# A change to a kernel

A Trainium2 kernel in Tile for eight cores. Each change is traced through the code before it is run; then its result is given, and at the end why.

## The reference

~~~python
import numpy as np
import jax
import jax.numpy as jnp
def _softmax(x, axis=-1):
    return jax.nn.softmax(x, axis=axis)
def _gelu(x):
    return jax.nn.gelu(x, approximate=True)
def _silu(x):
    return jax.nn.silu(x)
def _sigmoid(x):
    return jax.nn.sigmoid(x)
def _layernorm(x, axis=-1, eps=1e-05):
    m = jnp.mean(x, axis=axis, keepdims=True)
    v = jnp.var(x, axis=axis, keepdims=True)
    return (x - m) / jnp.sqrt(v + eps)
def _scatter_add(tgt, idx, src, axis=0):
    return tgt.at[idx].add(src)
def _segment_sum(src, seg, n):
    return jax.ops.segment_sum(src, seg, n)
kernel_name = 'mk_macaron_d1_jaxref_r8_2dbc9f'
def setup_float32(seed: int=0):
    np.random.seed(seed)
    _w = jnp.asarray
    def _L0_attn_setup():
        import jax, jax.numpy as jnp
        import numpy as np
        B, S, EMB = (2, 256, 512)
        NHEADS, KVHEADS, HEAD_D = (32, 8, 128)
        SPLITS = (NHEADS * HEAD_D, KVHEADS * HEAD_D, KVHEADS * HEAD_D)
        key = jax.random.key(0)
        k1, k2, k3 = jax.random.split(key, 3)
        q = jax.random.normal(k1, (B, S, EMB), dtype=jnp.float32)
        w_qkv = jax.random.normal(k2, (sum(SPLITS), EMB), dtype=jnp.float32) * 0.02
        w_dense = jax.random.normal(k3, (EMB, NHEADS * HEAD_D), dtype=jnp.float32) * 0.02
        return {'q': q, 'w_qkv': w_qkv, 'w_dense': w_dense}
    _L0_attn_in = _L0_attn_setup()
    def _L0_ffn_setup():
        import jax, jax.numpy as jnp
        import numpy as np
        HIDDEN = 512
        MOE_INTER = 128
        SHARED_INTER = 512
        NUM_EXPERTS = 16
        TOP_K = 2
        def _moe_forward(x, gate_w, w_gate_up, w_down, shared_w_gate_up, shared_w_down):
            orig_shape = x.shape
            x2 = x.reshape(-1, orig_shape[-1])
            gu_s = x2 @ shared_w_gate_up.T
            g_s, u_s = jnp.split(gu_s, 2, axis=-1)
            shared_out = jax.nn.silu(g_s) * u_s @ shared_w_down.T
            logits = x2 @ gate_w.T
            probs = jax.nn.softmax(logits, axis=-1)
            topk_vals, topk_idx = jax.lax.top_k(probs, TOP_K)
            topk_vals = topk_vals / jnp.sum(topk_vals, axis=-1, keepdims=True)
            combine = jnp.sum(jax.nn.one_hot(topk_idx, NUM_EXPERTS, dtype=x2.dtype) * topk_vals[..., None], axis=1)
            gu = jnp.einsum('th,eih->eti', x2, w_gate_up)
            g, u = jnp.split(gu, 2, axis=-1)
            act = jax.nn.silu(g) * u
            out_e = jnp.einsum('eti,ehi->eth', act, w_down)
            moe_out = jnp.einsum('eth,te->th', out_e, combine)
            return (moe_out + shared_out).reshape(orig_shape)
        key = jax.random.key(0)
        ks = jax.random.split(key, 6)
        s = 0.02
        hidden_states = jax.random.normal(ks[0], (2, 256, HIDDEN), dtype=jnp.float32)
        gate_w = jax.random.normal(ks[1], (NUM_EXPERTS, HIDDEN), dtype=jnp.float32) * s
        w_gate_up = jax.random.normal(ks[2], (NUM_EXPERTS, 2 * MOE_INTER, HIDDEN), dtype=jnp.float32) * s
        w_down = jax.random.normal(ks[3], (NUM_EXPERTS, HIDDEN, MOE_INTER), dtype=jnp.float32) * s
        shared_w_gate_up = jax.random.normal(ks[4], (2 * SHARED_INTER, HIDDEN), dtype=jnp.float32) * s
        shared_w_down = jax.random.normal(ks[5], (HIDDEN, SHARED_INTER), dtype=jnp.float32) * s
        return {'hidden_states': hidden_states, 'gate_w': gate_w, 'w_gate_up': w_gate_up, 'w_down': w_down, 'shared_w_gate_up': shared_w_gate_up, 'shared_w_down': shared_w_down}
    _L0_ffn_in = _L0_ffn_setup()
    _d = {'L0_attn_q': _L0_attn_in['q'], 'L0_attn_w_qkv': _L0_attn_in['w_qkv'], 'L0_attn_w_dense': _L0_attn_in['w_dense'], 'L0_ffn_gate_w': _L0_ffn_in['gate_w'], 'L0_ffn_w_gate_up': _L0_ffn_in['w_gate_up'], 'L0_ffn_w_down': _L0_ffn_in['w_down'], 'L0_ffn_shared_w_gate_up': _L0_ffn_in['shared_w_gate_up'], 'L0_ffn_shared_w_down': _L0_ffn_in['shared_w_down']}
    _x0 = _d['L0_attn_q']
    _d['L0_attn_q'] = jax.random.normal(jax.random.fold_in(jax.random.key(0), 1), (2, 512, 512), dtype=_x0.dtype)
    del _x0
    return _d
def reference_float32(L0_attn_q, L0_attn_w_qkv, L0_attn_w_dense, L0_ffn_gate_w, L0_ffn_w_gate_up, L0_ffn_w_down, L0_ffn_shared_w_gate_up, L0_ffn_shared_w_down):
    def _L0_attn_ref(q, w_qkv, w_dense):
        import jax, jax.numpy as jnp
        import numpy as np
        B, S, EMB = (2, 256, 512)
        NHEADS, KVHEADS, HEAD_D = (32, 8, 128)
        SPLITS = (NHEADS * HEAD_D, KVHEADS * HEAD_D, KVHEADS * HEAD_D)
        Bq, Sq, _ = q.shape
        qkv = q @ w_qkv.T
        qs, ks, vs = jnp.split(qkv, np.cumsum(SPLITS)[:-1], axis=-1)
        G = NHEADS // KVHEADS
        qh = qs.reshape(Bq, Sq, KVHEADS, G, HEAD_D)
        kh = ks.reshape(Bq, Sq, KVHEADS, HEAD_D)
        vh = vs.reshape(Bq, Sq, KVHEADS, HEAD_D)
        scale = 1.0 / jnp.sqrt(jnp.float32(HEAD_D))
        scores = jnp.einsum('bskgd,btkd->bkgst', qh, kh) * scale
        causal = jnp.tril(jnp.ones((Sq, Sq), dtype=bool))
        scores = jnp.where(causal, scores, jnp.finfo(scores.dtype).min)
        probs = jax.nn.softmax(scores, axis=-1)
        attn = jnp.einsum('bkgst,btkd->bskgd', probs, vh)
        attn = attn.reshape(Bq, Sq, NHEADS * HEAD_D)
        return attn @ w_dense.T
    def _L0_ffn_ref(hidden_states, gate_w, w_gate_up, w_down, shared_w_gate_up, shared_w_down):
        import jax, jax.numpy as jnp
        import numpy as np
        HIDDEN = 512
        MOE_INTER = 128
        SHARED_INTER = 512
        NUM_EXPERTS = 16
        TOP_K = 2
        def _moe_forward(x, gate_w, w_gate_up, w_down, shared_w_gate_up, shared_w_down):
            orig_shape = x.shape
            x2 = x.reshape(-1, orig_shape[-1])
            gu_s = x2 @ shared_w_gate_up.T
            g_s, u_s = jnp.split(gu_s, 2, axis=-1)
            shared_out = jax.nn.silu(g_s) * u_s @ shared_w_down.T
            logits = x2 @ gate_w.T
            probs = jax.nn.softmax(logits, axis=-1)
            topk_vals, topk_idx = jax.lax.top_k(probs, TOP_K)
            topk_vals = topk_vals / jnp.sum(topk_vals, axis=-1, keepdims=True)
            combine = jnp.sum(jax.nn.one_hot(topk_idx, NUM_EXPERTS, dtype=x2.dtype) * topk_vals[..., None], axis=1)
            gu = jnp.einsum('th,eih->eti', x2, w_gate_up)
            g, u = jnp.split(gu, 2, axis=-1)
            act = jax.nn.silu(g) * u
            out_e = jnp.einsum('eti,ehi->eth', act, w_down)
            moe_out = jnp.einsum('eth,te->th', out_e, combine)
            return (moe_out + shared_out).reshape(orig_shape)
        return _moe_forward(hidden_states, gate_w, w_gate_up, w_down, shared_w_gate_up, shared_w_down)
    x = L0_attn_q
    x = x + 0.5 * _L0_ffn_ref(_layernorm(x, axis=-1), L0_ffn_gate_w, L0_ffn_w_gate_up, L0_ffn_w_down, L0_ffn_shared_w_gate_up, L0_ffn_shared_w_down)
    x = x + _L0_attn_ref(_layernorm(x, axis=-1), L0_attn_w_qkv, L0_attn_w_dense)
    x = x + 0.5 * _L0_ffn_ref(_layernorm(x, axis=-1), L0_ffn_gate_w, L0_ffn_w_gate_up, L0_ffn_w_down, L0_ffn_shared_w_gate_up, L0_ffn_shared_w_down)
    return x
_drawn_inputs = setup_float32
def setup_float32(seed=0):
    import zlib
    import numpy as np
    out = dict(_drawn_inputs(seed))
    spreads = {}
    factors = {'L0_ffn_gate_w': 3.481, 'L0_ffn_w_gate_up': 3.236, 'L0_ffn_w_down': 3.238}
    for name, (base, spread) in spreads.items():
        noise = np.random.default_rng([zlib.crc32(name.encode()), seed]).standard_normal(out[name].shape)
        drawn = base * np.exp(spread * noise) if base else spread * noise
        out[name] = jnp.asarray(drawn.astype(out[name].dtype))
    for name, factor in factors.items():
        out[name] = (out[name] * factor).astype(out[name].dtype)
    return out
def setup_inputs():
    return {k: jnp.asarray(v).astype(jnp.bfloat16) for k, v in setup_float32(0).items()}
def reference(**inputs):
    out = reference_float32(**{k: v.astype(jnp.float32) for k, v in inputs.items()})
    return jax.tree.map(lambda v: v.astype(jnp.bfloat16), out)
~~~

## The kernel

This version passes the check below. Parts that the changes do not touch are left out, as marked.

~~~python
from concourse import mybir
import concourse.bass as bass
from concourse.masks import make_identity, make_causal_mask
BF = mybir.dt.bfloat16
F32 = mybir.dt.float32
AF = mybir.ActivationFunctionType
ALU = mybir.AluOpType
AX = mybir.AxisListType
EIGHT = ("core_a", "core_b", "hbm")
def input_shard_spec():
    return {
        "L0_attn_q": (None, EIGHT, None),
# ... lines 13 to 22 left out
class Scheduler:
# ... lines 24 to 33 left out
    def op(self, costs, fn, r=(), w=(), use=(), new=(), xfer=None, table=None):
        o = Op()
        o.costs, o.fn, o.reads, o.writes, o.new = costs, fn, list(r), list(w), list(new)
        o.uses = list(use) + [key for _, key in o.new]
        o.xfer, o.table, o.group = xfer, table, self.group
        o.lat = None if xfer is None else self.PRE + xfer + self.POST
        o.idx = len(self.ops)
        for tag, key in o.new:
            self.tag_of[key] = tag
        for key in o.uses:
            self.users.setdefault(key, []).append(o)
        o.preds = []
        for key in o.reads:
            o.preds += self.writer[key]
        for key in o.writes:
            self.writer.setdefault(key, []).append(o)
        for key in use:
            first = self.users[key][0]
            if first is not o:
                o.preds.append(first)
        o.preds = list({id(p): p for p in o.preds}.values())
        self.ops.append(o)
        return o
# ... lines 57 to 62 left out
    def levels(self):
        for o in self.ops:
            o.succs = []
        for o in self.ops:
            for p in o.preds:
                p.succs.append(o)
        for o in reversed(self.ops):
            best = 0.0
            if o.xfer is not None:
                o.lat = self.PRE + o.xfer + self.POST
# ... lines 73 to 79 stand in the diff
        table = None
        slot_free = {tag: [(0.0, i) for i in range(n)] for tag, n in self.slots.items()}
        slot_held = {}
        left = {key: len(u) for key, u in self.users.items()}
        waiting = [len(o.preds) for o in ops]
        ready = [o for o in ops if not o.preds]
        arrive = [0.0] * len(ops)
        order = []
        while ready:
            best = []
            for o in ready:
                t_slot = 0.0
                ok = True
                for tag, _ in o.new:
# ... lines 94 to 100 left out
                pick = None
                for eng, cost in o.costs.items():
                    t = max(free.get(eng, 0.0), t_slot)
                    for p in o.preds:
                        t = max(t, p.lat if p.xfer is not None else p.end + self.latency(p, p.eng, eng))
                    if eng == "S" and o.table and table not in o.table:
                        cost += self.TABLE
                    if pick is None or t + cost < pick[0]:
                        pick = (t + cost, t, eng)
# ... lines 110 to 112 left out
            _, o, pick = max((b for b in best if b[0] <= t0 + 0.06), key=lambda b: (prio(b[1]), -b[1].idx))
# ... lines 114 to 121 left out
            order.append(o)
            o.where = {}
            for tag, key in o.new:
                slot = min(slot_free[tag])
                slot_free[tag].remove(slot)
                slot_held[key] = [0.0, slot[1]]
                o.where[key] = slot[1]
            for key in o.uses:
                slot_held[key][0] = max(slot_held[key][0], o.end)
                left[key] -= 1
                if left[key] == 0:
                    slot_free[self.tag_of[key]].append(tuple(slot_held[key]))
            for s in o.succs:
                waiting[s.idx] -= 1
                if waiting[s.idx] == 0:
                    ready.append(s)
        assert len(order) == len(ops)
        order.sort(key=lambda o: o.start)
        return order, max(o.end for o in order)
def c_pe(*cols):
    return {"PE": sum(max(c, 64) for c in cols) / 1950.0 + 0.003 * len(cols)}
def c_v(n):
    return n / 960.0 + 0.065
def c_v2(n):
    return n / 1920.0 + 0.065
def c_s(n):
# ... lines 148 to 157 stand in the diff
class Kernel:
    def __init__(self, tc, ins, outs):
        self.tc, self.nc, self.ins, self.out = tc, tc.nc, ins, outs[0]
        self.S = Scheduler(SLOTS)
        self.T = {}
        self.n = 0
    def const(self, name, shape, dt):
        self.T[name] = self.cp.tile(shape, dt, name=name)
        return self.T[name]
    def take(self, tag, key, slot):
        shape, dt, pool = {
            "sc": ([128, 512], F32, self.ps),
            "mm": ([128, 512], F32, self.ps),
            "tp": ([128, 1024], BF, self.ps),
            "ex": ([128, 512], F32, self.ps),
            "sg": ([128, 512], F32, self.wk),
# ... lines 174 to 179 stand in the diff
    def op(self, costs, fn, r=(), w=(), use=(), new=(), xfer=None, table=None):
        def emit(o):
            for tag, key in new:
                if key not in self.T:
                    self.take(tag, key, o.where[key])
            fn(o.eng)
        return self.S.op(costs, emit, r, w, use, new, xfer, table)
    def copy(self, eng, out, in_):
        if eng == "V":
            self.nc.vector.tensor_copy(out, in_)
        elif eng == "P":
            self.nc.gpsimd.tensor_copy(out, in_)
        else:
            self.nc.scalar.copy(out, in_)
    def buffers(self):
# ... lines 195 to 247 stand in the diff
        nc, ins = self.nc, self.ins
        T = self.T
        x = ins["L0_attn_q"]
        gu = ins["L0_ffn_w_gate_up"].rearrange("e (m p) h -> p (e m) h", p=128)
        sgu = ins["L0_ffn_shared_w_gate_up"]
        wq = ins["L0_attn_w_qkv"]
        wd = ins["L0_ffn_w_down"]
        dma = nc.sync.dma_start
        self.const("x", [128, 512], BF)
        self.const("g_n", [16, 512], BF)
        self.const("gu_n", [128, 4, 512], BF)
        self.const("sgu_n", [128, 512], BF)
        self.const("dn_n", [128, 2, 4, 128], BF)
        self.const("sd_n", [128, 4, 64], BF)
        self.const("xr", [128, 2, 256], BF)
        self.const("qkv_n", [128, 6, 512], BF)
        self.const("wd_n", [128, 4, 512], BF)
# ... lines 265 to 269 left out
        self.load("g_n", lambda: dma(out=T["g_n"][:], in_=ins["L0_ffn_gate_w"][:, :]), 16384)
# ... lines 271 to 288 left out
    def attention_loads(self):
        nc, ins, T = self.nc, self.ins, self.T
# ... lines 291 to 296 left out
        self.op({"P": 0.2}, hold, r=[("X", ("ag0", 0))], w=["hold"])
        for key, lo, n in (("k", 4096, 128), ("v", 5120, 128), ("q", 0, 512)):
            m = {"q": 0, "k": 4, "v": 5}[key]
            def fn(lo=lo, n=n, m=m):
                dma(
                    out=T["qkv_n"][:, m : m + n // 128, :],
                    in_=wq[bass.ds(self.pid * n + lo, n), :].rearrange("(n p) h -> p n h", p=128),
                )
            self.load((key, "w_n"), fn, n * 1024, r=["hold"])
        self.load(
            "wd_n",
            lambda: dma(out=T["wd_n"][:], in_=ins["L0_attn_w_dense"].rearrange("(j p) c -> p j c", p=128)),
            524288,
            r=["hold"],
        )
    def identity(self):
        nc, T = self.nc, self.T
        self.const("ident", [128, 128], BF)
        self.const("mhalf", [128, 1], F32)
        def ident(eng):
            make_identity(nc, T["ident"][:])
            nc.gpsimd.memset(T["mhalf"][:], -0.5)
        self.op({"P": 0.7}, ident, w=["ident", "mhalf"])
    def constants(self):
# ... lines 321 to 327 stand in the diff
            self.const(f"act2{b}", [128, 512], BF)
# ... lines 329 to 346 stand in the diff
        def vec_consts(eng):
            nc.vector.tensor_scalar(T["identh"][:], T["ident"][:], 0.5, None, op0=ALU.mult)
            nc.vector.tensor_copy(T["identf"][:], T["ident"][:])
            pairs = lambda key: T[key][:].rearrange("p (w g) -> p w g", g=2)
# ... lines 351 to 365 stand in the diff
        fillers = []
        last = 0.0
        for i, o in enumerate(pe):
            gap = o.start - last
            if gap > 0.25 and last > 3.0:
                for q in pe[i:]:
                    if q.new and q.slot_at <= last:
                        break
                else:
                    q = None
                n = int((gap - 0.1) / 0.07)
                if q is not None:
                    fillers.append((last, q, n))
            last = o.end
        def fill(q, n):
            tag, key = q.new[0]
            if key not in T:
                self.take(tag, key, q.where[key])
            bank = T[key][:].bitcast(F32) if tag == "tp" else T[key][:]
            for _ in range(n):
                nc.tensor.matmul(bank[:, 0:128], lhsT=T["ident"][:], rhs=T["ident"][:], start=True, stop=True)
        todo = [(o.start, 1, lambda o=o: o.fn(o)) for o in order]
        todo += [(t, 0, lambda q=q, n=n: fill(q, n)) for t, q, n in fillers]
        todo.sort(key=lambda x: x[:2])
        for _, _, fn in todo:
            fn()
    def transposes(self, key, r, blocks, out, cols, cost_scale=1.0):
        nc, T = self.nc, self.T
        tp = ("tp", key)
# ... lines 395 to 398 left out
                nc.tensor.transpose(t[0:m, i * 128 : i * 128 + n], blk, T["ident"][0:n, 0:n])
        self.op(c_pe(*[128] * cols), pe, r=list(r) + ["ident"], w=[tp], new=[("tp", tp)])
        self.op(
# ... lines 402 to 405 left out
            use=[tp],
        )
    def ffn_tiles(self):
        for name, shape in (
            ("guT", [128, 4, 512]), ("sguT", [128, 4, 128]), ("dnT", [128, 2, 512]), ("sdT", [128, 512]), ("gT", [128, 4, 16]),
        ):
            self.const(name, shape, BF)
    def ffn_weights(self):
        T = self.T
        def rows(dst, src_key, src, m, key):
# ... lines 416 to 422 left out
        self.rows = rows
# ... lines 424 to 441 left out
    def attention_weights(self):
        T = self.T
        self.const("qkvT", [128, 4, 768], BF)
        self.const("wdT", [128, 4, 512], BF)
        for m in (4, 0, 5, 1, 2, 3):
            src = {4: "k", 5: "v"}.get(m, "q")
# ... lines 448 to 456 left out
    def first_norm(self):
        nc, T = self.nc, self.T
        for name, shape, dt in (
            ("st0", [128, 6], F32), ("mv0", [128, 2], F32), ("rstd0", [128, 1], F32), ("xn0", [128, 512], BF),
            ("ag0_src", [128, 2, 4, 64], BF), ("xT", [128, 4, 128], BF), ("ve0", [128, 1], F32),
        ):
# ... lines 463 to 482 left out
        tp = ("tp", "first")
# ... lines 484 to 500 left out
    def first_route(self):
        nc, T = self.nc, self.T
# ... lines 503 to 516 left out
        ex = ("ex", "first")
        def pe(eng):
            lg = T[ex]
            for kk in range(4):
                nc.tensor.matmul(lg[:, 0:16], lhsT=T["xT"][:, kk, :], rhs=T["gT"][:, kk, :], start=kk == 0, stop=kk == 3)
            for kk in range(4):
                nc.tensor.matmul(lg[:, 16:32], lhsT=T["ones"][:], rhs=T["gT"][:, kk, :], start=kk == 0, stop=kk == 3)
        self.op(c_pe(*[64] * 8), pe, r=["xT", "gT", "ones"], w=["lg0"], new=[("ex", ex)])
        for name, shape in (("gsum", [128, 16]), ("l0", [128, 16])):
            self.const(name, shape, F32)
        def logits(eng):
            nc.vector.tensor_copy(T["gsum"][:], T[ex][:, 16:32])
            self.logits("l0", 128, T[ex][:, 0:16], T["mv0"][:, 0:1], T["rstd0"][:])
# ... lines 530 to 536 stand in the diff
        out = T[dst][0:n, :]
        nc.vector.scalar_tensor_tensor(
            out=out, in0=T["gsum"][0:n, :], scalar=mean, in1=raw, op0=ALU.mult, op1=ALU.subtract, reverse1=True
        )
        nc.vector.tensor_scalar(out, out, rstd, None, op0=ALU.mult)
    def route(self, name, ex, logits, r, n):
# ... lines 543 to 549 stand in the diff
        def top(eng):
            nc.vector.max(t("m8")[0:n, :], logits())
            nc.vector.tensor_scalar(
                t("nmid")[0:n, :], t("m8")[0:n, 0:1], t("m8")[0:n, 1:2], -0.5, op0=ALU.add, op1=ALU.mult
            )
            nc.vector.tensor_scalar(t("msk")[0:n, :], logits(), t("m8")[0:n, 1:2], 0.5, op0=ALU.is_ge, op1=ALU.mult)
        self.op({"V": 0.6}, top, r=r, w=[("top", name)], use=[ex])
        self.op(
            {"S": 0.15},
            lambda eng: nc.scalar.activation(t("th")[0:n, :], logits(), AF.Tanh, bias=t("nmid")[0:n, :]),
            r=[("top", name)],
            w=[("th", name)],
# ... lines 562 to 610 stand in the diff
            if e < 2:
                self.op(
                    c_pe(*[512] * 4), lambda eng, g=g, e=e: proj(eng, g, "guT", e * 256), r=[xkey, ("guT", 2 * e)], w=[g],
                    new=[("sc", g)],
                )
                self.op(
                    c_pe(*[512] * 4), lambda eng, u=u, e=e: proj(eng, u, "guT", e * 256 + 128), r=[xkey, ("guT", 2 * e + 1), g],
# ... lines 618 to 630 stand in the diff
                self.op(
# ... lines 632 to 641 stand in the diff
                    c_pe(*[512] * 4), lambda eng, g=g: proj(eng, g, "sguT", 0), r=[xkey, "sguT"], w=[g], new=[("sc", g)]
                )
                self.op(
                    {"S": c_s(512)},
                    lambda eng, g=g, sg=sg: nc.scalar.activation(T[sg][0:64, :], T[g][0:64, :], AF.Silu),
                    r=[g], w=[sg], use=[g], new=[("sg", sg)], table=("silu",),
                )
                self.op(
                    {"V": c_v(512)},
                    lambda eng, g=g, sg=sg: nc.vector.tensor_mul(
                        *self.by_tile(s, b, T[f"act2{b}"][0:64, :], T[g][64:128, :], T[sg][0:64, :])
                    ),
                    r=[sg, ("act2", b)] + ([("ffn_done", 0, b)] if s else []), w=[a], use=[g, sg],
# ... lines 655 to 662 left out
        self.project_out(0 if s == 0 else 2, b, down, 3, acts + [("dnT", 0), ("dnT", 1), "sdT"], acts[:2])
        self.S.writer.setdefault(("ffn_done", s, b), []).extend(self.S.writer[("src", 0 if s == 0 else 2, b)])
    def project_out(self, r, b, mm, n, reads, use):
        nc, T = self.nc, self.T
        src = self.sources[r, b]
        for t in range(4):
            o = ("o", r, b, t)
            self.op(c_pe(*[512] * n), lambda eng, o=o, t=t: mm(eng, o, t), r=reads, w=[o], use=use, new=[("mm", o)])
            self.op(
                {"V": c_v(512), "S": c_s(512)},
# ... lines 673 to 719 stand in the diff
        n = f"_{r}_{b}"
        acc = lambda: T["xs" + n][:]
        self.const("xs" + n, [128, 256], F32)
# ... lines 723 to 732 stand in the diff
            ("xn", [128, 256], BF), ("hi", [128, 4, 64], BF), ("xhi", [128, 256], BF), ("xlo", [128, 256], BF),
        ):
            self.const(nm + n, shape, dt)
        t = lambda nm: T[nm + n]
        self.op({"V": 0.42}, lambda eng: nc.vector.bn_stats(t("st")[:], acc()), r=[("acc", r, b)], w=[("st", r, b)])
        def swap(eng):
            nc.tensor.matmul(T[ex][:, 256:262], lhsT=T["identf"][:], rhs=t("st")[:], start=True, stop=True)
            nc.tensor.matmul(T[ex][:, 262:268], lhsT=T["swapf"][:], rhs=t("st")[:], start=True, stop=True)
        self.op({"PE": 0.06}, swap, r=[("st", r, b), "vconst"], w=[("pr", r, b)], new=[("ex", ex)])
        def var(eng):
            nc.vector.bn_aggr(t("mv")[:], T[ex][:, 256:268])
            nc.vector.tensor_scalar(t("ve")[:], t("mv")[:, 1:2], 1e-5, None, op0=ALU.add)
        self.op({"V": 0.33}, var, r=[("pr", r, b)], w=[("ve", r, b)], use=[ex])
        self.op(
            {"P": 0.5},
# ... lines 748 to 750 left out
        self.op(
            {"V": 0.36},
            lambda eng: nc.vector.tensor_scalar(
                t("xn")[:], acc(), t("mv")[:, 0:1], t("mv")[:, 1:2], op0=ALU.subtract, op1=ALU.mult
# ... lines 755 to 757 left out
        region = lambda: T[ex][:, 384:512].bitcast(BF)
# ... lines 759 to 763 left out
        self.op(c_pe(128, 128), turn, r=[("xn", r, b)], w=[("t", r, b)], use=[ex])
# ... lines 765 to 767 left out
            {"V": 0.27}, lambda eng: nc.vector.tensor_copy(by_col(t("hi")[:]), by_row(region())), r=[("t", r, b)],
# ... lines 769 to 778 left out
            {"V": c_v(256)}, lambda eng: nc.vector.tensor_sub(t("xlo")[:], acc(), t("xhi")[:]), r=[("xhi", r, b)],
# ... lines 780 to 783 left out
    def second_route(self, b, ex, by_row, by_col):
        nc, T = self.nc, self.T
        n = f"_1_{b}"
        t = lambda nm: T[nm + n]
        tp = ("tp", "res", b)
        for nm, shape, dt in (("xp", [128, 2, 4, 64], BF), ("l", [64, 16], F32)):
            self.const(nm + n, shape, dt)
        def turn(eng):
            for x, nm in enumerate(("xhi", "xlo")):
                for c in range(2):
                    lo = x * 256 + c * 128
                    nc.tensor.transpose(T[tp][:, lo : lo + 128], t(nm)[:, c * 128 : c * 128 + 128], T["ident"][:])
        self.op(c_pe(*[128] * 4), turn, r=[("xhi", 1, b), ("xlo", 1, b)], w=[tp], new=[("tp", tp)])
        for x in range(2):
            self.op(
                {"V": c_v2(256), "S": c_s(256)},
                lambda eng, x=x: self.copy(
                    eng, by_col(t("xp")[:, x, :, :]), by_row(T[tp][:, x * 256 : x * 256 + 256])
                ),
                r=[tp], w=[("xp", b)], use=[tp],
            )
        def pe(eng):
            for i in range(8):
                nc.tensor.matmul(
                    T[ex][0:64, 272:288], lhsT=t("xp")[:, i // 4, i % 4, :], rhs=T["gT"][:, i % 4, :], start=i == 0, stop=i == 7
                )
        self.op({"PE": 0.5}, pe, r=[("xp", b), "gT"], w=[("lg", b)], use=[ex])
        self.op(
            {"PE": 0.05},
            lambda eng: nc.tensor.matmul(
                T[ex][0:64, 288:290], lhsT=T["evenf"][:], rhs=t("mv")[:], start=True, stop=True
            ),
            r=[("rstd", 1, b)], w=[("mv64", b)], use=[ex],
        )
        self.op(
            {"V": 0.4},
            lambda eng: self.logits("l" + n, 64, T[ex][0:64, 272:288], T[ex][0:64, 288:289], T[ex][0:64, 289:290]),
# ... lines 821 to 827 stand in the diff
        xa = lambda: X["ag", 0, b]
        for nm, shape in (("qkT", [128, 5, 512]), ("v", [128, 4, 128]), ("attnT", [128, 4, 512])):
            self.const(f"{nm}{b}", shape, BF)
        for nm in ("nmax", "ssum", "rsum"):
            self.const(f"{nm}{b}", [128, 4, 4, 1], F32)
        qkT, v, attnT, nmax, ssum, rsum = [T[f"{nm}{b}"] for nm in ("qkT", "v", "attnT", "nmax", "ssum", "rsum")]
        for m in (4, 0, 1, 5, 2, 3):
            o = ("qkv", b, m)
            if m == 5:
# ... lines 837 to 843 left out
                self.op(c_pe(*[128] * 16), pe, r=[xkey, ("qkvT", m)], w=[o], new=[("mm", o)])
# ... lines 845 to 866 left out
        for st in range(4):
            pT = ("pT", b, st)
            w = (st + 1) * 128
            per = 512 // w if st < 2 else 1
            for h0 in range(0, 4, per):
                heads = list(range(h0, h0 + per))
                sc, p = ("s", b, st, h0), ("p", b, st, h0)
# ... lines 874 to 882 left out
                self.op(
                    c_pe(*[w, 128] * per), scores, r=[("qkvo", b, 4), "mask"] + [("qkvo", b, h) for h in heads], w=[sc],
                    new=[("sc", sc)],
                )
                view = lambda key, w=w, per=per: T[key][:, 0 : per * w].rearrange("p (h w) -> p h w", h=per)
                self.op(
                    {"V": c_v(per * w)},
                    lambda eng, sc=sc, view=view, st=st, h0=h0, per=per: nc.vector.tensor_reduce(
# ... lines 891 to 899 left out
                for i in range(per):
                    self.op(
                        {"S": c_s(w) + 0.1}, lambda eng, i=i, exps=exps: exps(eng, i=i), r=[("max",) + sc], w=[("e",) + sc],
                        use=[sc] + ([p] if i else []), new=[("p", p)] if i == 0 else [], table=("exp",),
# ... lines 904 to 917 left out
            for h0, nh in [(0, 4)] if st < 2 else [(0, 2), (2, 2)]:
                tp = ("tp", b, st, h0)
# ... lines 920 to 930 left out
                self.op(
                    c_pe(*[128] * (nh * blk)), turn, r=[("pn", "s", b, st, g) for g in ps_], w=[tp],
                    use=[("p", b, st, g) for g in ps_], new=[("tp", tp)],
# ... lines 934 to 940 left out
                self.op(
                    {"V": c_v2(nh * blk * 128), "S": c_s(nh * blk * 128)}, back, r=[tp], w=[("pTw", b, st)],
                    use=[tp] + ([pT] if h0 else []), new=[] if h0 else [("pT", pT)],
# ... lines 944 to 963 left out
    def build(self):
# ... lines 965 to 973 left out
        for b in range(2):
            self.S.group = ("ffn0", b)
            self.ffn(0, b)
            self.after(0, b)
            self.S.group = ("attn", b)
            self.attention(b)
            self.after(1, b)
            self.S.group = ("ffn1", b)
            self.ffn(1, b)
            self.output(b)
        self.S.levels()
        order, _ = self.S.run(lambda o: o.level + BIAS.get(o.group, 0.0))
        self.keep_warm(order)
def kernel(tc, ins, outs):
    k = Kernel(tc, ins, outs)
    with (
        tc.sbuf_pool(name="const", bufs=1) as cp,
        tc.sbuf_pool(name="wk", bufs=2) as wk,
        tc.psum_pool(name="ps", bufs=2) as ps,
    ):
# ... lines 994 to 1001 stand in the diff
~~~

## The check

Each version is built for the chip and then run in the instruction-level simulator with its race detector on. The run must end, and the outputs must be finite and agree with the reference within bounds. A version can fail by a data race, a semaphore race, a deadlock, NaN or inf, wrong values, a read of memory that it has not written, or a refusal by the build. The simulator fills memory that was never written with NaN and refuses most reads of bytes that still belong to an earlier tile. Tile gives a tile its slot at its first write; tiles of one tag take their slots in the order in which the code first writes them, while other ready work may be reordered; a deadlock over slots is found when the kernel is built.

## Change 1, to the kernel above

~~~diff
--- before.py
+++ after.py
@@ -73,7 +73,7 @@
             e = min(o.costs, key=o.costs.get)
             for s in o.succs:
                 best = max(best, s.level + self.latency(o, e, min(s.costs, key=s.costs.get)))
-            o.level = best + o.costs[e]
+            o.level = best + o.costs[e] if e != "D" or o.succs == [] else 1e3 - o.idx
     def run(self, prio):
         ops = self.ops
         free = {}
@@ -148,10 +148,8 @@
     return n / 1200.0 + 0.055
 SLOTS = {
     "sc": 3, "mm": 2, "tp": 2, "ex": 1,
-    "sg": 3, "t1": 3, "act": 3, "p": 6, "pT": 3,
+    "sg": 3, "t1": 3, "act": 3, "p": 6, "pT": 3, "cb": 2,
 }
-def halves(r, b):
-    return ((0, 64), (1, 64)) if (r, b) == (2, 1) else ((0, 128),)
 BIAS = {
     ("ffn0", 0): 3.4, ("ffn0", 1): 0.0, ("attn", 0): -1.7, ("attn", 1): -7.9, ("ffn1", 0): -8.4, ("ffn1", 1): -6.9,
 }
@@ -174,6 +172,7 @@
             "t1": ([128, 512], F32, self.wk),
             "act": ([128, 512], BF, self.wk),
             "p": ([128, 512], BF, self.wk),
+            "cb": ([128, 2, 512], F32, self.wk),
             "pT": ([128, 4, 4, 128], BF, self.wk),
         }[tag]
         self.T[key] = pool.tile(shape, dt, name=f"{tag}{slot}", bufs=1)
@@ -195,53 +194,58 @@
         shapes = {}
         for b in range(2):
             shapes["ag0", b] = [128, 4, 512]
-        shapes["c0"] = [128, 2, 512]
+        shapes["c0",] = [1, 2048]
         for b in range(2):
-            shapes["c1", b] = [128, 512]
+            shapes["c1", b] = [1, 1024]
             for r in range(3):
-                for h, rows in halves(r, b):
-                    shapes["rs", r, b, h] = [rows, 8, 256] if r == 2 else [128, 256]
+                if (r, b) != (2, 1):
+                    shapes["rs", r, b] = [128, 256]
             for r in range(2):
                 shapes["ag", r, b] = [128, 4, 512]
-            for h, rows in halves(2, b):
-                shapes["ag", 2, b, h] = [rows, 8, 256]
+        shapes["ag", 2, 0] = [128, 8, 256]
+        for q in range(4):
+            shapes["part", q] = [128, 512]
         self.X = {}
         for key, shape in shapes.items():
-            name = "x_" + "_".join(str(c) for c in (key if isinstance(key, tuple) else (key,)))
-            self.X[key] = self.cp.tile(shape, BF, name=name)
-        self.slot = {key: i for i, key in enumerate(shapes)}
-        self.signal = {(r, b): len(shapes) + 2 * r + b for r in range(2) for b in range(2)}
+            self.X[key] = self.cp.tile(shape, F32 if key[0] in ("c0", "c1") else BF, name="x_" + "_".join(map(str, key)))[:]
+        rows = self.cp.tile([128, 8, 512], BF, name="x_rows")
+        for q in range(4):
+            self.X["rows", q] = rows[q * 32 : q * 32 + 16]
+        self.slot = {key: i for i, key in enumerate(self.X)}
+        self.signal = {}
+        for r in range(3):
+            for b in range(2):
+                self.signal[r, b] = len(self.X) + len(self.signal)
         self.sources = {}
         for r in range(3):
             for b in range(2):
-                self.sources[r, b] = self.cp.tile([128, 4, 512], BF, name=f"src{r}{b}")
-        return [self.landing(key) for key in shapes]
-    def landing(self, key):
-        return self.X[key][0:32] if key == "c0" or key[0] == "c1" else self.X[key][:]
+                if r == 2:
+                    self.sources[r, b] = self.sources[0, b]
+                else:
+                    self.sources[r, b] = self.cp.tile([128, 4, 512], BF, name=f"src{r}{b}")
+        return list(self.X.values())
     def transfer(self, key):
-        if key == "c0" or key[0] == "c1":
-            return 0.18
-        return 0.728 if key in (("rs", 2, 1, 0), ("rs", 2, 1, 1), ("ag", 2, 1, 0), ("ag", 2, 1, 1)) else 1.456
+        return {"c0": 0.18, "c1": 0.09, "part": 0.364, "rows": 0.364}.get(key[0], 1.456)
     def send(self, key, src, r, dst=None, **pattern):
         def fn(eng):
-            buf = self.landing(key)
+            buf = self.X[key]
             sem = self.cc.sems[self.slot[key]]
             inc = self.cc.remote_dma_broadcast_einops(dst(buf) if dst else buf, src(), remote_sem=sem, **pattern)
             self.cc.wait_inc(sem, inc, acquire=[buf])
         self.op({"P": 0.1}, fn, r=r, w=[("X", key)], xfer=self.transfer(key))
     def send_sum(self, r, b):
-        src, dst = self.sources[r, b], self.X["rs", r, b, 0]
+        src, dst = self.sources[r, b], self.X["rs", r, b]
         def ready(eng):
             signal = self.cc.sems[self.signal[r, b]]
             inst = self.cc.remote_sem_update_broadcast(signal, release_for_reading=[src[:]])
             self.cc.wait_inc(signal, inst.ins.remote_sem_inc(), block_collective=True, acquire=[])
-            sem = self.cc.sems[self.slot["rs", r, b, 0]]
+            sem = self.cc.sems[self.slot["rs", r, b]]
             inc = self.cc.remote_dma_broadcast_einops(
-                dst[:], src[:].rearrange("p t h -> p (t h)"), remote_sem=sem, reduce="R (S p) (q f) -> S (p q) f",
+                dst, src[:].rearrange("p t h -> p (t h)"), remote_sem=sem, reduce="R (S p) (q f) -> S (p q) f",
                 sizes=dict(p=16, q=8), op=ALU.add,
             )
-            self.cc.wait_inc(sem, inc, acquire=[dst[:]], acquire_for_writing=[src[:]])
-        self.op({"P": 0.6}, ready, r=[("src", r, b)], w=[("X", ("rs", r, b, 0))], xfer=2.913)
+            self.cc.wait_inc(sem, inc, acquire=[dst], acquire_for_writing=[src[:]])
+        self.op({"P": 0.6}, ready, r=[("src", r, b)], w=[("X", ("rs", r, b))], xfer=2.913)
     def load(self, key, fn, nbytes, r=()):
         self.op({"D": nbytes / 330e3 + 0.02}, lambda eng: fn(), r=r, w=[key])
     def loads(self):
@@ -321,7 +325,7 @@
         nc, T = self.nc, self.T
         for name, shape, dt in (
             ("identh", [128, 128], BF), ("ones", [128, 128], BF), ("mask", [128, 128], BF), ("identf", [128, 128], F32),
-            ("swapf", [128, 128], F32), ("evenf", [128, 64], F32), ("sel", [128, 2, 128], BF), ("id2", [32, 16], BF),
+            ("swapf", [128, 128], F32), ("evenf", [128, 64], F32), ("zero", [128, 16], BF), ("blocks", [128, 16], BF),
         ):
             self.const(name, shape, dt)
         for b in range(2):
@@ -329,18 +333,10 @@
         def fill(key, ap, value, n, r=("ag0_src",)):
             self.op({"P": n / 1150.0 + 0.03}, lambda eng: nc.gpsimd.memset(ap(), value), r=r, w=[key])
         self.op({"V": 0.14}, lambda eng: nc.vector.memset(T["ones"][:], 1.0), w=["ones"])
-        fill("sel0", lambda: T["sel"][:], 0.0, 256)
-        zeros = []
-        for key, ap in [(("c0", b), self.X["c0"][:, b, :]) for b in range(2)] + [
-            (("c1", b), self.X["c1", b][:]) for b in range(2)
-        ]:
-            for lo, hi in ((32, 64), (64, 128)):
-                zeros.append((("cz", key), lambda ap=ap, lo=lo, hi=hi: ap[lo:hi, :]))
+        fill("zero", lambda: T["zero"][:], 0.0, 16)
         for b in range(2):
             fill(("act2", b), lambda b=b: T[f"act2{b}"][64:128, :], 0.0, 512)
         fill("sdT", lambda: T["sdT"][64:128, :], 0.0, 512)
-        for key, ap in zeros:
-            fill(key, ap, 0.0, 512)
         self.op(
             {"P": 0.4}, lambda eng: make_causal_mask(nc, T["mask"][:], mask_val=-1e30), r=["ag0_src"], w=["mask"]
         )
@@ -351,15 +347,10 @@
             for g in range(2):
                 nc.vector.tensor_copy(pairs("swapf")[:, :, g], pairs("ident")[:, :, 1 - g])
             nc.vector.tensor_copy(T["evenf"][:], pairs("ident")[:, :, 0])
-            nc.vector.tensor_add(T["id2"][:], T["ident"][0:32, 0:16], T["ident"][0:32, 16:32])
-        self.op({"V": 1.0}, vec_consts, r=["ident", "ag0_src"], w=["vconst"])
-        def sel(eng):
-            vpid = nc.vector.partition_id()
-            for e in range(2):
-                nc.vector.tensor_copy(
-                    T["sel"][0:32, e, :], T["id2"][:, bass.ds(vpid * 2 + e, 1)].to_broadcast([32, 128])
-                )
-        self.op({"V": 0.6}, sel, r=["vconst", "sel0"], w=["sel"])
+            nc.vector.tensor_reduce(
+                T["blocks"][:], T["identh"][:].rearrange("k (r p) -> k p r", p=16), axis=AX.X, op=ALU.max
+            )
+        self.op({"V": 1.1}, vec_consts, r=["ident", "ag0_src"], w=["vconst"])
     def keep_warm(self, order):
         nc, T = self.nc, self.T
         pe = [o for o in order if o.eng == "PE"]
@@ -530,7 +521,8 @@
         self.op({"V": 0.7}, logits, r=["lg0", "rstd0", "st0"], w=["logits0", "gsum"], use=[ex])
         self.route("0", ex, lambda: T["l0"][:], ["logits0"], 128)
         self.send(
-            "c0", lambda: T["cT0"][:].rearrange("p (b t) -> p b t", b=2), [("cT", "0")], repeat="R p b t -> S p b (R t)"
+            ("c0",), lambda: T["cT0"][:].rearrange("p (b t) -> p b t", b=2), [("cT", "0")],
+            rearrange="R (S e) b t -> S (b e R t)", sizes=dict(e=2), strict_dest=False,
         )
     def logits(self, dst, n, raw, mean, rstd):
         nc, T = self.nc, self.T
@@ -543,7 +535,7 @@
         nc, T = self.nc, self.T
         for nm, shape, dt in (
             ("m8", [128, 8], F32), ("nmid", [128, 1], F32), ("th", [128, 16], F32), ("msk", [128, 16], F32),
-            ("cw", [128, 16], F32), ("cc", [128, 32], BF), ("cT", [32, 128], BF),
+            ("cw", [128, 16], F32), ("cT", [16, 128], F32),
         ):
             self.const(nm + name, shape, dt)
         t = lambda nm: T[nm + name]
@@ -562,49 +554,48 @@
             use=[ex],
             table=("exp", "silu"),
         )
-        def weights(eng):
-            nc.vector.scalar_tensor_tensor(
+        self.op(
+            {"V": 0.1},
+            lambda eng: nc.vector.scalar_tensor_tensor(
                 out=t("cw")[0:n, :], in0=t("th")[0:n, :], scalar=1.0, in1=t("msk")[0:n, :], op0=ALU.add, op1=ALU.mult
-            )
-            nc.vector.tensor_copy(t("cc")[0:n, 0:16], t("cw")[0:n, :])
-            nc.vector.tensor_sub(t("cc")[0:n, 16:32], t("cw")[0:n, :], t("cc")[0:n, 0:16])
-        self.op({"V": 0.55}, weights, r=[("th", name)], w=[("cc", name)])
-        region = lambda: T[ex][0:32, 128:192].bitcast(BF)[:, 0:n]
-        self.op(
-            c_pe(128),
-            lambda eng: nc.tensor.transpose(region(), t("cc")[0:n, :], T["ident"][0:n, 0:n]),
-            r=[("cc", name)],
-            w=[("ccT", name)],
-            use=[ex],
-        )
-        self.op(
-            {"V": 0.13},
-            lambda eng: nc.vector.tensor_copy(t("cT")[:, 0:n], region()),
-            r=[("ccT", name)],
-            w=[("cT", name)],
-            use=[ex],
+            ),
+            r=[("th", name)], w=[("cw", name)],
+        )
+        region = lambda: T[ex][0:16, 128 : 128 + n]
+        self.op(
+            c_pe(256),
+            lambda eng: nc.tensor.transpose(region(), t("cw")[0:n, :], T["identf"][0:n, 0:n]),
+            r=[("cw", name), "vconst"], w=[("cwT", name)], use=[ex],
+        )
+        self.op(
+            {"V": 0.2}, lambda eng: nc.vector.tensor_copy(t("cT")[:, 0:n], region()), r=[("cwT", name)],
+            w=[("cT", name)], use=[ex],
         )
     def by_tile(self, s, b, out, *ins):
         if (s, b) != (1, 1):
             return (out, *ins)
-        order = "i (h q s p) -> i s h p q"
         return (
-            out.rearrange(order, h=2, q=2, s=8),
-            *[x.rearrange("i (s h p q) -> i s h p q", s=8, h=2, q=2) for x in ins],
+            out.rearrange("i (q s p) -> i s q p", q=4, s=8),
+            *[x.rearrange("i (s q p) -> i s q p", s=8, q=4) for x in ins],
         )
     def ffn(self, s, b):
         nc, T, X = self.nc, self.T, self.X
         if s == 0:
-            xkey, ckey = ("X", ("ag0", b)), ("X", "c0")
+            xkey, ckey = ("X", ("ag0", b)), ("X", ("c0",))
             xk = lambda kk: X["ag0", b][:, kk, :]
-            cT = lambda: X["c0"][:, b, :]
+            crow = X["c0",][:, b * 1024 : b * 1024 + 1024]
         else:
             xkey, ckey = ("X", ("ag", 1, b)), ("X", ("c1", b))
             xk = lambda kk: X["ag", 1, b][:, kk, :]
-            cT = lambda: X["c1", b][:]
-        ckeys = [ckey, ("cz", ("c0" if s == 0 else "c1", b))]
+            crow = X["c1", b]
+        cb = ("cb", s, b)
+        self.op(
+            {"P": 1.45},
+            lambda eng: nc.gpsimd.partition_broadcast(T[cb][:].rearrange("p e t -> p (e t)"), crow),
+            r=[ckey], w=[cb], new=[("cb", cb)],
+        )
         for e in (0, 1, 2):
-            g, u, sg, t1, a, cb = [(nm, s, b, e) for nm in ("g", "u", "sg", "t1", "act", "cb")]
+            g, u, sg, t1, a = [(nm, s, b, e) for nm in ("g", "u", "sg", "t1", "act")]
             def proj(eng, key, wt, lo):
                 for kk in range(4):
                     nc.tensor.matmul(T[key][:], lhsT=T[wt][:, kk, lo : lo + 128], rhs=xk(kk), start=kk == 0, stop=kk == 3)
@@ -618,13 +609,6 @@
                     w=[u], new=[("sc", u)],
                 )
                 self.op(
-                    c_pe(512),
-                    lambda eng, cb=cb, e=e: nc.tensor.matmul(
-                        T[cb][:].bitcast(F32), lhsT=T["sel"][:, e, :], rhs=cT(), start=True, stop=True
-                    ),
-                    r=ckeys + ["sel", u], w=[cb], new=[("tp", cb)],
-                )
-                self.op(
                     {"S": c_s(512)}, lambda eng, g=g, sg=sg: nc.scalar.activation(T[sg][:], T[g][:], AF.Silu), r=[g], w=[sg],
                     use=[g], new=[("sg", sg)], table=("silu",),
                 )
@@ -632,10 +616,11 @@
                     {"V": c_v(512)}, lambda eng, u=u, sg=sg, t1=t1: nc.vector.tensor_mul(T[t1][:], T[u][:], T[sg][:]),
                     r=[u, sg], w=[t1], use=[u, sg], new=[("t1", t1)],
                 )
-                self.op(
-                    {"V": c_v(512)},
-                    lambda eng, a=a, t1=t1, cb=cb: nc.vector.tensor_mul(*self.by_tile(s, b, T[a][:], T[cb][:].bitcast(F32), T[t1][:])),
-                    r=[t1, cb], w=[a], use=[t1, cb], new=[("act", a)],
+                def weigh(eng, a=a, t1=t1, cb=cb, e=e):
+                    mul = (nc.vector if eng == "V" else nc.gpsimd).tensor_mul
+                    mul(*self.by_tile(s, b, T[a][:], T[cb][:, e, :], T[t1][:]))
+                self.op(
+                    {"V": c_v(512), "P": 1.2}, weigh, r=[t1, cb], w=[a], use=[t1, cb], new=[("act", a)],
                 )
             else:
                 self.op(
@@ -673,47 +658,61 @@
                 lambda eng, o=o, t=t: self.copy(eng, src[:, t, :], T[o][:]),
                 r=[o], w=[("src", r, b)], use=[o],
             )
-            for h, rows in halves(r, b):
-                last = 3 if rows == 128 else 2 * h + 1
-                if t == last and r < 2:
-                    self.send_sum(r, b)
-                elif t == last:
-                    self.send(
-                        ("rs", r, b, h), lambda h=h, n=rows // 32: src[:, h * n : h * n + n, :].rearrange("p t h -> p (t h)"),
-                        [("src", r, b)], rearrange="R (S p) (q f) -> S (p q) R f", sizes=dict(p=16, q=rows // 16),
-                    )
-    def residual_in(self, r, b, acc, lhsT):
-        nc, T = self.nc, self.T
-        m = f"_{r - 1}_{b}"
-        nc.tensor.matmul(acc, lhsT=lhsT, rhs=T["xhi" + m][:], start=True, stop=False)
-        nc.tensor.matmul(acc, lhsT=lhsT, rhs=T["xlo" + m][:], start=False, stop=False)
+            if (r, b) == (2, 1):
+                self.send(
+                    ("part", t), lambda t=t: src[:, t, :], [("src", r, b)], rearrange="R (S p) f -> S (R p) f",
+                    sizes=dict(p=16),
+                )
+        if (r, b) != (2, 1):
+            self.send_sum(r, b)
     def output(self, b):
         nc, T, X = self.nc, self.T, self.X
-        for h, rows in halves(2, b):
-            ex = ("ex", 2, b, h)
-            y = f"y_{b}_{h}"
-            acc = lambda ex=ex, rows=rows: T[ex][0:rows, 0:256]
-            def total(eng, h=h, rows=rows, acc=acc):
-                self.residual_in(2, b, acc(), T["ident"][:, h * rows : h * rows + rows])
-                for c in range(8):
-                    nc.tensor.matmul(
-                        acc(), lhsT=T["identh"][0:rows, 0:rows], rhs=X["rs", 2, b, h][:, c, :], start=False, stop=c == 7
-                    )
+        if b == 0:
+            y = self.const("y", [128, 256], BF)
             self.op(
-                c_pe(*[256] * 10), total, r=[("X", ("rs", 2, b, h)), ("xhi", 1, b), ("xlo", 1, b), "vconst"], w=[("acc", 2, b, h)],
-                new=[("ex", ex)],
-            )
-            self.const(y, [rows, 256], BF)
+                {"V": 0.34},
+                lambda eng: nc.vector.scalar_tensor_tensor(
+                    out=y[:], in0=X["rs", 2, 0], scalar=0.5, in1=T["xs_1_0"][:], op0=ALU.mult, op1=ALU.add
+                ),
+                r=[("X", ("rs", 2, 0)), ("acc", 1, 0)], w=["y"],
+            )
+            self.send(("ag", 2, 0), lambda: y[:], ["y"], repeat="R p f -> S p R f")
+            rows = self.out[0].rearrange("(r t) (g f) -> (t g) r f", r=8, g=2)
+            self.op({"D": 1.56}, lambda eng: nc.sync.dma_start(out=rows, in_=X["ag", 2, 0]), r=[("X", ("ag", 2, 0))])
+            return
+        for q in range(4):
+            acc = ("yq", q)
+            y = self.const(f"y{q}", [16, 512], BF)
+            def residual(eng, q=q, acc=acc):
+                out = T[acc][0:16, :]
+                nc.tensor.matmul(out, lhsT=T["zero"][:], rhs=T["guT"][:, 0, :], start=True, stop=False)
+                for g in range(2):
+                    pick = T["ident"][:, q * 32 + g : q * 32 + 32 : 2]
+                    for part in ("xhi_1_1", "xlo_1_1"):
+                        nc.tensor.matmul(out[:, g * 256 : g * 256 + 256], lhsT=pick, rhs=T[part][:], start=False, stop=False)
             self.op(
-                {"V": c_v(256), "S": c_s(256)}, lambda eng, y=y, acc=acc: self.copy(eng, T[y][:], acc()),
-                r=[("acc", 2, b, h)], w=[("y", b, h)], use=[ex],
-            )
-            self.send(("ag", 2, b, h), lambda y=y: T[y][:], [("y", b, h)], repeat="R p f -> S p R f")
-            def store(eng, h=h):
-                n = 128 // rows
-                rows_out = self.out[b].rearrange("(r h t) (g f) -> h (t g) r f", r=8, h=n, g=2)
-                nc.sync.dma_start(out=rows_out[h], in_=X["ag", 2, b, h][:])
-            self.op({"D": 0.1}, store, r=[("X", ("ag", 2, b, h))])
+                c_pe(512, *[256] * 4), residual, r=[("xhi", 1, 1), ("xlo", 1, 1), "zero", ("src", 2, 1)], w=[("yr", q)],
+                new=[("sc", acc)],
+            )
+            self.op(
+                c_pe(512),
+                lambda eng, q=q, acc=acc: nc.tensor.matmul(
+                    T[acc][0:16, :], lhsT=T["blocks"][:], rhs=X["part", q], start=False, stop=True
+                ),
+                r=[("yr", q), ("X", ("part", q)), "vconst"], w=[acc], use=[acc],
+            )
+            for eng, lo in (("V", 0), ("S", 256)):
+                self.op(
+                    {eng: c_v(256)},
+                    lambda eng, acc=acc, y=y, lo=lo: self.copy(eng, y[:, lo : lo + 256], T[acc][0:16, lo : lo + 256]),
+                    r=[acc], w=[("y", q)], use=[acc],
+                )
+            self.send(("rows", q), lambda y=y: y[:], [("y", q)], repeat="R p f -> S p R f")
+            rows = self.out[1].rearrange("(r q p) f -> q p r f", r=8, q=4)[q]
+            self.op(
+                {"D": 0.4}, lambda eng, q=q, rows=rows: nc.sync.dma_start(out=rows, in_=X["rows", q]),
+                r=[("X", ("rows", q))],
+            )
     def after(self, r, b):
         nc, T, X = self.nc, self.T, self.X
         ex = ("ex", r, b)
@@ -723,10 +722,10 @@
         def begin(eng):
             old = T["xr"][:, b, :] if r == 0 else T[f"xs_{r - 1}_{b}"][:]
             nc.vector.scalar_tensor_tensor(
-                out=acc(), in0=X["rs", r, b, 0][:], scalar=0.5 if r == 0 else 1.0, in1=old, op0=ALU.mult, op1=ALU.add
-            )
-        self.op(
-            {"V": 0.34}, begin, r=[("X", ("rs", r, b, 0)), "xr" if r == 0 else ("acc", r - 1, b)], w=[("acc", r, b)],
+                out=acc(), in0=X["rs", r, b], scalar=0.5 if r == 0 else 1.0, in1=old, op0=ALU.mult, op1=ALU.add
+            )
+        self.op(
+            {"V": 0.34}, begin, r=[("X", ("rs", r, b)), "xr" if r == 0 else ("acc", r - 1, b)], w=[("acc", r, b)],
         )
         for nm, shape, dt in (
             ("st", [128, 6], F32), ("st2", [128, 2, 6], F32), ("mv", [128, 2], F32), ("ve", [128, 1], F32),
@@ -821,7 +820,10 @@
             r=[("lg", b), ("mv64", b), "gsum"], w=[("logits", b)], use=[ex],
         )
         self.route(f"_{b}", ex, lambda: t("l")[:], [("logits", b)], 64)
-        self.send(("c1", b), lambda: T[f"cT_{b}"][:, 0:64], [("cT", f"_{b}")], repeat="R p t -> S p (R t)")
+        self.send(
+            ("c1", b), lambda: T[f"cT_{b}"][:, 0:64], [("cT", f"_{b}")], rearrange="R (S e) t -> S (e R t)",
+            sizes=dict(e=2), strict_dest=False,
+        )
     def attention(self, b):
         nc, T, X = self.nc, self.T, self.X
         xkey = ("X", ("ag", 0, b))
@@ -994,8 +996,8 @@
         k.cp, k.wk, k.ps = cp, wk, ps
         bufs = k.buffers()
         with tc.collective(
-            replica_groups=[list(range(8))], shared_outs=bufs, shared_ins=[k.sources[r, b][:] for r in range(2) for b in range(2)],
-            sems=len(bufs) + 4
+            replica_groups=[list(range(8))], shared_outs=bufs, shared_ins=[src[:] for src in k.sources.values()],
+            sems=len(bufs) + len(k.signal)
         ) as cc, tc.manual_schedule():
             k.cc = cc
             k.build()
~~~

### Trace

1. Hunks in order.
 - `levels`: a "D" op with successors gets level `1e3 - o.idx`; schedule order only.
 - `SLOTS` and `take`: new SBUF tag "cb", 2 slots of [128, 2, 512] F32; `halves` goes.
 - `buffers`: "c0" and "c1" become one-partition F32 rows; one "rs" per (r, b) except (2, 1); four "part"; four "rows" views of one tile; `sources[2, b]` aliases `sources[0, b]`; six signals.
 - `send`, `send_sum`: X holds APs; "rs" keys lose h.
 - Constants: `sel`, `id2` and the zero fills go; `zero`, `blocks` come.
 - `route`: F32 `cT` [16, 128], transposed through `identf` into ex columns 128:128+n.
 - `by_tile`: new order (q s p).
 - `ffn`: `partition_broadcast` replaces the `sel` matmul; `weigh` may run on V or P.
 - `project_out`, `output`: reduce for (2, 0); four parts and four row tiles for (2, 1).
 - `after`, c1 send and `kernel`: renames, all sources in `shared_ins`, more sems.

2. Levels. Output stores have no successors and keep the normal formula. `hold` feeds loads, so its predecessors inherit about 1e3. `run` still takes an op only when `waiting` reaches 0, so emission remains topological and no cycle can come from priorities.

3. Semaphore slots. X has ag0 2, c0 1, c1 2, rs 5, ag 4, ag2 1, part 4, rows 4 = 23. Signals take 23 to 28. `sems=len(bufs) + len(k.signal)` = 29, so every index is in range. Signal (2, 1) = 28 is never raised or waited on. Each slot serves one send, so no wait can be met by another transfer's increments.

4. Space. c0 grows 2 to 8 KiB, c1 2 to 8, rs round 2 falls 12 to 0.5, ag round 2 falls 12 to 4, part adds 4, rows 8, cb 8, sources lose 8, y tiles add about 3. Net growth is about 7.5 KiB less small constants. The printed tiles sum to roughly 185 KiB against about 208 KiB usable; the left-out tiles are small ones as far as their users show. PSUM remains 3+2+2+1 = 8 banks.

5. Does `route` read `vconst` before its writer exists in `self.writer`? The build order is left out, but `first_route` already reads "ones", whose writer is registered only in `constants()`, where `vconst` is registered too. So the key exists. `identf` is F32, `cw` F32 and the output F32, so dtypes agree. Columns 128:256 (n=128) miss 0:32, and 128:192 (n=64) miss 256:268, 272:290 and 384:512.

6. The transpose clears bank bits in its quadrant. Is another group open in that ex bank? `cw` depends on `logits`, which depends on the finished logit matmuls, and `mv64` is a single start/stop matmul read by `logits`. None is open.

7. Combine rows. c0: `"R (S e) b t -> S (b e R t)"`, e=2: core S receives experts 2S, 2S+1 at b*1024 + e*512 + R*64 + t. `crow` for b=1 is 1024:2048; broadcast as `p (e t)`, `T[cb][:, e, :]` is expert e over 512 tokens. c1 is the same without b. Every element of the row is delivered by some R, so removing the zero fills leaves nothing unwritten that is read: no matmul contracts over the other partitions any more. The collective call's handling of `strict_dest=False` is not printed.

8. `partition_broadcast` runs on GpSimd, SBUF to SBUF; GpSimd cannot touch PSUM, and neither operand is there. `weigh` on "P" reads `cb` and `t1`, both in the `wk` pool, so SBUF as well. Pool-to-Pool reads across Q7 cores need a semaphore wait by the Trainium skill's GPSIMD page; the broadcast writes all partitions and `weigh` may follow on Pool. Tile tracks the read-after-write on `T[cb]` and makes that wait.

9. Late binding: `cb` and `crow` are set once per `ffn` call and no longer reassigned in the loop; `weigh` freezes a, t1, cb, e. Slots for "cb": keys (0,0), (0,1), (1,0), (1,1); a slot returns after the broadcast and two weighs. Those weighs need nothing from the later cb keys, so two slots suffice.

10. Token order for (1, 1). Input column is s*64 + q*16 + p, output column q*128 + s*16 + p. The old order (h q s p) also put tile t = 2h+q in one 128-block, so the hidden `down`, which reads tiles by t, sees the same blocks. src[s*16+p, q, :] holds token s*64+q*16+p. Part: `"R (S p) f -> S (R p) f"` puts row R*16+p, 128 rows, shape [128, 512].

11. `blocks`: max over r of identh viewed `k p r` gives 0.5 where k mod 16 = p. The matmul sums eight cores' rows and halves them. `identh` is written earlier in the same function; Tile orders it.

12. Residual. Row of `xhi_1_1` is local token*2+g. For q=0, g=0, pick columns are 0,2,..,30; q=1, g=1: 33..63; q=3, g=1: 97..127. Sixteen each, so out[p] is token q*16+p, half g. The first matmul with `zero` and start=True writes all 512 columns and sets their bits; the next four and the parts accumulate, the last stops. `guT` is finite weights already used. `zero` is filled on P and listed in reads.

13. Four "yq" keys on three "sc" slots: the fourth residual waits for the first copies, which need only part 0 and yr 0. No cycle. The V and S copies read one bank; does that collide? Tile serializes same-bank accesses of two engines within one tensor.

14. Stores. out[1] `"(r q p) f -> q p r f"` is token r*64+q*16+p, matching rows [16, 8, 512]. For b=0, `y` is 0.5*rs + xs_1_0; reduce row p*8+2t+g is the layout already used by rounds 0 and 1, and store row (t g) agrees.

15. Source reuse: can V or S overwrite `sources[0, b]` in round 2 while a peer's reduce still reads it? `acquire_for_writing=[src[:]]` sits on the round-0 wait. Furthermore, round 2 begins from ag(1, b) of all peers, each of which follows that peer's rs(0, b) and rs(1, b). So every peer has finished reading. For (2, 0) a separate signal releases the new contents. `shared_ins` now names two tiles twice; the collective's treatment of duplicates is not printed, and no printed line makes it a fault.

16. Removed waits: `sel`, `cz` and `residual_in` have no remaining readers in the printed lines. Old "rs" and "ag" keys with h are renamed at every printed consumer.

17. Weighing: no index, shape, bank or semaphore fault follows. The riskiest access is the round-2 write to the aliased sources, closed by `acquire_for_writing=[src[:]]` and the chain through ag(1, b). Unprinted collective behaviour (duplicate inputs, one-row destinations) carries the residual doubt. The forecast is a pass.

Verdict before the run: it passes the check (chance of passing: 73 in 100).

### Result

The version passed the check.

## Why change 1 passed

A near version produced NaN or inf:

~~~text
concourse.bass_interp.WorkerFailure: Worker process crashed during simulation: 2 (exit code 1), 3 (exit code 1), 4 (exit code 1), 5 (exit code 1), 6 (exit code 1), 7 (exit code 1), 8 (exit code 1)
Worker 2 raised bass_rust.NonfiniteError: cT0_172 has 1 nan elements, 0.1953125%
(The other workers' errors are in this exception's `raised`, and on stderr.)
~~~

From that version to this one:

~~~diff
--- before.py
+++ after.py
@@ -195,7 +195,7 @@
         for b in range(2):
             shapes["ag0", b] = [128, 4, 512]
-        shapes["c0",] = [1, 4096]
+        shapes["c0",] = [1, 2048]
         for b in range(2):
-            shapes["c1", b] = [1, 2048]
+            shapes["c1", b] = [1, 1024]
             for r in range(3):
                 if (r, b) != (2, 1):
@@ -208,5 +208,5 @@
         self.X = {}
         for key, shape in shapes.items():
-            self.X[key] = self.cp.tile(shape, BF, name="x_" + "_".join(map(str, key)))[:]
+            self.X[key] = self.cp.tile(shape, F32 if key[0] in ("c0", "c1") else BF, name="x_" + "_".join(map(str, key)))[:]
         rows = self.cp.tile([128, 8, 512], BF, name="x_rows")
         for q in range(4):
@@ -522,5 +522,5 @@
         self.route("0", ex, lambda: T["l0"][:], ["logits0"], 128)
         self.send(
-            ("c0",), lambda: T["cT0"][:].bitcast(BF).rearrange("p (b t) -> p b t", b=2), [("cT", "0")],
+            ("c0",), lambda: T["cT0"][:].rearrange("p (b t) -> p b t", b=2), [("cT", "0")],
             rearrange="R (S e) b t -> S (b e R t)", sizes=dict(e=2), strict_dest=False,
         )
@@ -584,5 +584,5 @@
             xkey, ckey = ("X", ("ag0", b)), ("X", ("c0",))
             xk = lambda kk: X["ag0", b][:, kk, :]
-            crow = X["c0",][:, b * 2048 : b * 2048 + 2048]
+            crow = X["c0",][:, b * 1024 : b * 1024 + 1024]
         else:
             xkey, ckey = ("X", ("ag", 1, b)), ("X", ("c1", b))
@@ -592,5 +592,5 @@
         self.op(
             {"P": 1.45},
-            lambda eng: nc.gpsimd.partition_broadcast(T[cb][:].rearrange("p e t -> p (e t)"), crow.bitcast(F32)),
+            lambda eng: nc.gpsimd.partition_broadcast(T[cb][:].rearrange("p e t -> p (e t)"), crow),
             r=[ckey], w=[cb], new=[("cb", cb)],
         )
@@ -822,5 +822,5 @@
         self.route(f"_{b}", ex, lambda: t("l")[:], [("logits", b)], 64)
         self.send(
-            ("c1", b), lambda: T[f"cT_{b}"][:, 0:64].bitcast(BF), [("cT", f"_{b}")], rearrange="R (S e) t -> S (e R t)",
+            ("c1", b), lambda: T[f"cT_{b}"][:, 0:64], [("cT", f"_{b}")], rearrange="R (S e) t -> S (e R t)",
             sizes=dict(e=2), strict_dest=False,
         )
~~~

The easiest place to break was the routing row. `cT` is now F32 and crosses cores by `self.send`. What keeps it right is `F32 if key[0] in ("c0", "c1") else BF` in `buffers`, with the send source `T["cT0"][:].rearrange("p (b t) -> p b t", b=2)`: both ends are F32, so the check for finite values sees the weights themselves.

The near version made those tiles BF and sent `T["cT0"][:].bitcast(BF)`. Each F32 word was then two bf16 numbers. The lower half is arbitrary mantissa bits; where its eight exponent bits are all ones and the seven bits below them are not all zero, it reads as NaN. The message fits: 0.1953125% is 1 of 512, and one destination's share is 2 experts x 128 tokens x 2 halves = 512. That the bad element is a lower half is likely; the message gives no index.

The deciding rule comes from the message and the lines that differ: the simulator tests the sent view for finite values in that view's dtype. A copy without a cast would keep the bytes. The near version on a chip is not run.

The aliased `sources[2, b]` is safe too: `acquire_for_writing=[src[:]]` holds the round-2 writes until all the peers' reads of round 0 are counted.

The trace in hindsight. The forecast was right. Step 7 carries the routing rows, with the indices b*1024 + e*512 + R*64 + t correct, and step 5 checks that the transpose is F32 throughout; neither asks in which dtype the send views the bytes. Step 15 closes the source reuse correctly.

Step 4 is false in "The printed tiles sum to roughly 185 KiB": they come to about 203 KiB, of which landing buffers are 58.5, `wk` tags 41 and sources 16. That is still under 208 KiB, and the net growth of 7.5 KiB is right.

Step 10 rested on the left-out `down`. The result settles the doubts on `strict_dest=False`, one-row destinations and the twice-named `shared_ins`, as far as the simulator goes.

To carry over. When a transfer is changed to carry F32 data, check the dtype of both the source view and the landing tile: a bf16 bitcast of F32 words can show NaN to a check for finite values although every F32 value is finite.
